# A change to a kernel

A Trainium2 kernel in raw Bass. Each change is traced through the code before it is run; then its result is given, and at the end why.

## The inputs

From the reference program:

~~~python
kernel_name = 'mk_adj_ffn_d1_adj_r2_1cf44f'
~~~

The reference program's inputs, by name, type and shape:

~~~text
x: float32 [32, 256, 128]
adj: float32 [256, 256]
L0_gnn_W_lin: float32 [128, 128]
L0_gnn_W_val: float32 [128, 128]
L0_gnn_a: float32 [4, 32]
L0_gnn_W_out: float32 [128, 128]
L0_gnn_src: int32 [256]
L0_gnn_dst: int32 [256]
L0_ffn_Wr: float32 [128, 8]
L0_ffn_br: float32 [8]
L0_ffn_W1: float32 [8, 128, 256]
L0_ffn_b1: float32 [8, 256]
L0_ffn_W2: float32 [8, 256, 128]
L0_ffn_b2: float32 [8, 128]
L0_ffn_gamma: float32 [128]
L0_ffn_beta: float32 [128]
~~~

## The kernel

This version passes the check below. Parts that the changes do not touch are left out, as marked.

~~~python
import concourse.bass as bass
from concourse import mybir
from contextlib import ExitStack
def gnn_moe_program(nc, x, adj, nets, a_col, router, experts, edges_row, edges_col, br, b2, gamma, beta, out):
    f32 = mybir.dt.float32
    f32r = mybir.dt.float32r
    i32 = mybir.dt.int32
    u32 = mybir.dt.uint32
    ALU = mybir.AluOpType
    ACT = mybir.ActivationFunctionType
    AX = mybir.AxisListType
    P = 128
    B, N, D = x.shape
    C = N // P
    E = edges_row.shape[1]
    K = E // P
    H = 4
    DH = D // H
    X = br.shape[0]
    F = (experts.shape[1] // X) // 2 // P * P
    FC = F // P
    EW = F + FC + FC * D
    TOP = 2
    ROWS = B * H
    G = 2
    NP = B // G
    T = G * C
    CAPACITY = float(-(-B * N * 5 // 4 // X))
    SLOPE = 0.2
    LN_EPS = 1e-5
    LOG_EPS = 1e-8
    LOW = -1e30
    ctx = ExitStack()
    with ctx:
        def sb(name, shape, dt=f32):
            return ctx.enter_context(nc.sbuf_tensor(name, shape, dt))
        def sem(name):
            return ctx.enter_context(nc.semaphore(name))
        x_sb = sb("x_sb", [P, B * N // P * D])
        v_sb = sb("v_sb", [P, B * K * D])
        uT_sb = v_sb
        nets_sb = sb("nets_sb", [P, 3 * D])
        experts_sb = sb("experts_sb", [P, X * EW])
        gamma_sb = sb("gamma_sb", [P, D])
        beta_sb = sb("beta_sb", [P, D])
        router_sb = sb("router_sb", [P, X])
        br_sb = sb("br_sb", [B, X])
        b2_sb = sb("b2_sb", [X, D])
        adj_sb = sb("adj_sb", [P, C * N])
        a_sb = sb("a_sb", [P, 1])
        a_heads = sb("a_heads", [P, H])
        ident = sb("ident", [P, P])
        ones = sb("ones", [P, P])
# ... lines 54 to 65 left out
        before = sb("before", [P, K * E])
        rank = sb("rank", [P, K])
        place = sb("place", [P, K * E])
        placed = sb("placed", [P, K * 2 * E])
# ... lines 70 to 72 left out
        target_of = sb("target_of", [P, C * E])
        gather = sb("gather", [P, C * 2 * E], f32r)
        spread = sb("spread", [P, K * N])
        target_hot = sb("target_hot", [P, K * N])
        adj_pick = sb("adj_pick", [P, K * N])
        log_adj = sb("log_adj", [P, K])
        same = sb("same", [P, E + 1])
        start_low = sb("start_low", [P, E])
        is_last = sb("is_last", [P, E])
        stats = sb("stats", [P, 2 * T * 6])
        mean_var = sb("mean_var", [P, 2 * T * 2])
        var_eps = sb("var_eps", [P, 2 * T])
        rstd = sb("rstd", [P, 2 * T])
        shift = sb("shift", [P, 2 * C])
        z = sb("z", [P, 2 * T * D])
        z_hi = sb("z_hi", [P, 2 * T * D], f32r)
        z_lo = sb("z_lo", [P, 2 * T * D], f32r)
        gathered = sb("gathered", [P, 2 * G * 2 * E])
        q_low = sb("q_low", [P, 2 * G * E])
        act_q = sb("act_q", [P, 2 * G * E])
        av = sb("av", [P, 2 * G * K * D])
        yT = sb("yT", [P, 2 * G * N])
# ... lines 95 to 102 left out
        seg_sum = sb("seg_sum", [ROWS, E])
        attn = sb("attn", [ROWS, E])
        attn_e = sb("attn_e", [P, K * ROWS])
        route = sb("route", [B, 24 * X])
        top_i = sb("top_i", [B, 8], u32)
        small = sb("small", [B, 16])
        spread_w = sb("spread_w", [B, B * 2 * TOP])
        dense_wT = sb("dense_wT", [X, B])
        weight_bc = sb("weight_bc", [P, B * 2 * TOP])
        offsets_i = sb("offsets_i", [P, B * TOP], i32)
        b2_mix = sb("b2_mix", [P, B])
        w1_sel = sb("w1_sel", [P, 2 * G * TOP * (F + FC)])
        w2_sel = sb("w2_sel", [P, 2 * G * TOP * FC * D])
        hT = sb("hT", [P, 2 * G * TOP * FC * N])
        sT = sb("sT", [P, 2 * G * N])
        y = z
        y_gamma = q_low
        y_beta = act_q
        psum = ctx.enter_context(nc.psum_tensor("psum", [P, 8 * 512], f32))
        banks = [psum[:, n * 512:(n + 1) * 512] for n in range(8)]
        XCH = 8
        s_edges, s_nets, s_adj, s_route_in, s_experts = (sem(n) for n in (
            "s_edges", "s_nets", "s_adj", "s_route_in", "s_experts"))
        s_x = [sem(f"s_x_in{n}") for n in range(XCH)]
        s_const, s_ident, s_prep, s_prep_pe, s_prep_act = (sem(n) for n in (
            "s_const", "s_ident", "s_prep", "s_prep_pe", "s_prep_act"))
        s_stats, s_mv, s_ve, s_rstd, s_z, s_zhi, s_zlo, s_G, s_gt, s_vp, s_vs, s_lr, s_e = (
            sem(n) for n in ("s_stats", "s_mv", "s_ve", "s_rstd", "s_z", "s_zhi", "s_zlo", "s_G", "s_gt",
                             "s_vp", "s_vs", "s_lr", "s_e"))
        s_sm, s_sm_pe, s_sm_act = sem("s_sm"), sem("s_sm_pe"), sem("s_sm_act")
        s_av, s_y, s_ys, s_o, s_x1, s_shift, s_u_dve, s_u_act, s_t, s_ut = (
            sem(n) for n in ("s_av", "s_y", "s_ys", "s_o", "s_x1", "s_shift", "s_u_dve", "s_u_act", "s_t", "s_ut"))
        s_rt, s_rt_pe, s_rt_act = sem("s_rt"), sem("s_rt_pe"), sem("s_rt_act")
        s_w1, s_w2, s_h, s_gelu, s_f, s_s, s_tr, s_yn, s_yg, s_yb, s_res, s_out = (
            sem(n) for n in ("s_w1", "s_w2", "s_h", "s_gelu", "s_f", "s_s", "s_tr", "s_yn", "s_yg", "s_yb",
                             "s_res", "s_out"))
        block = ctx.enter_context(nc.Block())
        def live(n):
            return not isinstance(n, int) or 0 <= n < NP
        def turns(eng, lag, turn):
            head = max(lag + lag % 2, 2)
            for i in range(head):
                turn(i, i % 2)
            with eng.Fori(head // 2, NP // 2) as j:
                turn(2 * j, 0)
                turn(2 * j + 1, 1)
            for i in range(NP, NP + lag):
                turn(i, i % 2)
        def cut(t, b, width, at=0, n=None):
            return t[:, bass.ds(b * width + at, width if n is None else n)]
        W_LIN, W_VAL, W_OUT = (nets_sb[:, n * D:(n + 1) * D] for n in range(3))
        def layer_norm_scale(pool, n, s, done):
            var = cut(mean_var, s, 2 * T).rearrange("p (t k) -> p t k", k=2)[:, :, 1]
            nc.gpsimd.tensor_tensor(cut(var_eps, s, T), var, ln_eps[:, :], ALU.add).then_inc(s_ve, 1)
            pool.wait_ge(s_ve, done + n + 1)
            nc.gpsimd.tensor_tensor(cut(rstd, s, T), cut(var_eps, s, T), minus_half[:, :],
                                    ALU.pow).then_inc(s_rstd, 1)
        def statistics(src, s):
            for t in range(T):
                last = nc.vector.bn_stats(cut(stats, s, T * 6, t * 6, 6), src[:, t * D:(t + 1) * D])
            last.then_inc(s_stats, 1)
        def means(s):
            for t in range(T):
                last = nc.vector.bn_aggr(cut(mean_var, s, T * 2, t * 2, 2), cut(stats, s, T * 6, t * 6, 6))
            last.then_inc(s_mv, 1)
        def normed(dst, src, s, slots, done):
            for t in slots:
                last = nc.vector.tensor_scalar(dst[:, t * D:(t + 1) * D], src[:, t * D:(t + 1) * D],
# ... lines 171 to 174 left out
        def _(sp):
            step = B // XCH
            def load_x(n):
                sp.dma_start(x_sb[:, n * step * C * D:(n + 1) * step * C * D]
                             .rearrange("p (b k) -> p b k", b=step),
                             x[n * step:(n + 1) * step].rearrange("b (p c) d -> p b (c d)", p=P)
                             ).then_inc(s_x[n], 16)
            sp.dma_start(edges_row_i[:], edges_row[0].partition_broadcast(P)).then_inc(s_edges, 16)
            sp.dma_start(edges_col_i[:], edges_col).then_inc(s_edges, 16)
            load_x(0)
            sp.dma_start(nets_sb[:], nets).then_inc(s_nets, 16)
            sp.dma_start(a_sb[:], a_col).then_inc(s_nets, 16)
            sp.dma_start(adj_sb[:].rearrange("p (c m) -> p c m", c=C),
                         adj.rearrange("(p c) m -> p c m", p=P)).then_inc(s_adj, 16)
            for n in range(1, XCH):
                load_x(n)
            sp.dma_start(router_sb[:], router).then_inc(s_route_in, 16)
            sp.dma_start(br_sb[:], br.partition_broadcast(B)).then_inc(s_route_in, 16)
            sp.dma_start(b2_sb[:], b2).then_inc(s_route_in, 16)
            sp.dma_start(gamma_sb[:], gamma.partition_broadcast(P)).then_inc(s_route_in, 16)
            sp.dma_start(beta_sb[:], beta.partition_broadcast(P)).then_inc(s_route_in, 16)
            sp.dma_start(experts_sb[:], experts).then_inc(s_experts, 16)
            with sp.Fori(0, NP) as n:
                sp.wait_ge(s_res, n + 1)
                sp.dma_start(out[bass.ds(n * G, G)].rearrange("b (p c) d -> p b (c d)", p=P),
                             cut(x_sb, n, T * D).rearrange("p (b k) -> p b k", b=G)).then_inc(s_out, 16)
            sp.wait_ge(s_out, 16 * NP)
        @block.gpsimd
        def _(pool):
# ... lines 204 to 209 left out
            nc.gpsimd.iota(node_row[:].rearrange("p (c n) -> p c n", c=C), [[1, C], [C, P]], base=0,
                           channel_multiplier=0, allow_small_or_imprecise_dtypes=True).then_inc(s_const, 1)
            nc.gpsimd.memset(ones[:], 1.0).then_inc(s_const, 1)
            nc.gpsimd.memset(minus_half[:], -0.5).then_inc(s_const, 1)
            nc.gpsimd.memset(ln_eps[:], LN_EPS).then_inc(s_const, 1)
            nc.gpsimd.memset(ident[:], 0.0).then_inc(s_ident, 1)
            pool.wait_ge(s_ident, 1)
            nc.gpsimd.affine_select(out=ident[:], in_=ident[:], compare_op=ALU.not_equal, fill=1.0, base=0,
                                    pattern=[[-1, P]], channel_multiplier=1).then_inc(s_ident, 1)
            pool.wait_ge(s_const, 7)
            def turn(n, s):
                pool.wait_ge(s_mv, n + 1)
                layer_norm_scale(pool, n, s, 0)
            turns(pool, 0, turn)
            def turn(n, s):
                pool.wait_ge(s_mv, NP + n + 1)
                if not isinstance(n, int) or n >= 2:
                    pool.wait_ge(s_u_act, n - 1)
                layer_norm_scale(pool, n, s, NP)
            turns(pool, 0, turn)
            pool.wait_ge(s_route_in, 16 * 5)
            def turn(i, r):
                if live(i):
                    pool.wait_ge(s_mv, 2 * NP + i + 1)
                    layer_norm_scale(pool, i, r, 2 * NP)
                if live(i - 1):
                    n, s = i - 1, (r + 1) % 2
                    pair = [cut(t, s, T * D).rearrange("p (t d) -> p t d", t=T) for t in (y, y_gamma, y_beta)]
                    pool.wait_ge(s_yn, n + 1)
                    nc.gpsimd.tensor_tensor(pair[1], pair[0], gamma_sb[:].unsqueeze(1).to_broadcast([P, T, D]),
                                            ALU.mult).then_inc(s_yg, 1)
                    pool.wait_ge(s_yg, n + 1)
                    nc.gpsimd.tensor_tensor(pair[2], pair[1], beta_sb[:].unsqueeze(1).to_broadcast([P, T, D]),
                                            ALU.add).then_inc(s_yb, 1)
            turns(pool, 1, turn)
        @block.scalar
        def _(act):
            nc.scalar.preload_act_table_set("natural_log_exp_and_others")
            act.wait_ge(s_prep, PREP_ADJ)
            nc.scalar.activation(log_adj[:], rank[:], ACT.Ln).then_inc(s_prep_act, 1)
            def turn(i, r):
                if live(i - 2):
                    n, s = i - 2, r
                    act.wait_ge(s_z, n + 1)
                    nc.scalar.copy(cut(z_hi, s, T * D), cut(z, s, T * D)).then_inc(s_zhi, 1)
                if live(i - 3):
                    n, s = i - 3, (r + 1) % 2
                    act.wait_ge(s_G, n + 1)
                    nc.scalar.copy(cut(gathered, s, G * 2 * E), psum[:, 2 * s * 512:(2 * s + G) * 512]
                                   ).then_inc(s_gt, 1)
                if live(i - 4):
                    n, s = i - 4, r
                    act.wait_ge(s_vp, n + 1)
                    nc.scalar.mul(cut(q_low, s, G * E), banks[4 + s], SLOPE)
                    nc.scalar.copy(cut(v_sb, n, G * K * D), banks[6]).then_inc(s_vs, 1)
            turns(act, 4, turn)
            act.wait_ge(s_sm, SM_SHIFTED)
            nc.scalar.activation(expo[:], shifted[:], ACT.Exp).then_inc(s_sm_act, 1)
            def turn(i, r):
                if live(i - 2):
                    n, s = i - 2, r
                    act.wait_ge(s_y, n + 1)
                    nc.scalar.copy(cut(yT, s, G * N), banks[s]).then_inc(s_ys, 1)
                if live(i - 7):
                    n, s = i - 7, (r + 1) % 2
                    act.wait_ge(s_t, n + 1)
                    for g in range(G):
                        last = nc.scalar.activation(cut(uT_sb, n, G * N, g * N, N),
                                                    banks[4 + s][:, g * N:(g + 1) * N], ACT.Copy,
                                                    accum_out=cut(usum, n, G, g, 1))
                    last.then_inc(s_ut, 1)
                if live(i - 5):
                    n, s = i - 5, (r + 1) % 2
                    act.wait_ge(s_shift, n + 1)
                    if isinstance(i, int) and i >= NP:
                        act.wait_ge(s_t, n - 1)
                    for c in range(C):
                        t = C + c
                        last = nc.scalar.activation(cut(u, s * T + t, D), cut(x_sb, n, T * D, t * D, D),
                                                    ACT.Identity, bias=cut(shift, s, C, c, 1),
                                                    scale=cut(rstd, s, T, t, 1))
                    last.then_inc(s_u_act, 1)
            turns(act, 7, turn)
            act.wait_ge(s_rt, RT_SHIFT1)
            nc.scalar.activation(route[:, 3 * X:4 * X], route[:, 2 * X:3 * X], ACT.Exp).then_inc(s_rt_act, 1)
            act.wait_ge(s_rt, RT_SHIFT2)
            nc.scalar.activation(route[:, 9 * X:10 * X], route[:, 8 * X:9 * X], ACT.Exp).then_inc(s_rt_act, 1)
            act.wait_ge(s_rt, RT_DIFF)
            nc.scalar.activation(small[:, 8:9], small[:, 7:8], ACT.Exp).then_inc(s_rt_act, 1)
            nc.scalar.preload_act_table(ACT.Gelu)
            def choose_w1(n, s, g):
                for k in range(TOP):
                    off = nc.scalar.value_load(offsets_i[0:1, bass.ds((n * G + g) * TOP + k, 1)],
                                               min_val=0, max_val=(X - 1) * EW)
                    last = nc.scalar.copy(cut(w1_sel, (s * G + g) * TOP + k, F + FC),
                                          experts_sb[:, bass.ds(off, F + FC)])
                last.then_inc(s_w1, 1)
            act.wait_ge(s_experts, 16)
            act.wait_ge(s_rt, RT_OFFSETS)
            for g in range(G):
                choose_w1(0, 0, g)
            def turn(n, s):
                for g in range(G):
                    act.wait_ge(s_h, G * n + g + 1)
                    for k in range(TOP):
                        for c in range(FC):
                            m = (s * G + g) * TOP + k
                            last = nc.scalar.activation(
                                cut(hT, m * FC + c, N), banks[2 * g + k][:, c * N:(c + 1) * N], ACT.Gelu,
                                bias=cut(w1_sel, m, F + FC, F + c, 1))
                    last.then_inc(s_gelu, 1)
                    if live(n + 1) and not (isinstance(n, int) and n == NP - 1):
                        choose_w1(n + 1, (s + 1) % 2, g)
            for n in range(2):
                turn(n, n)
            with act.Fori(1, NP // 2 - 1) as j:
# ... lines 326 to 330 left out
        def _(dve):
            prep = [0]
            def chain(ins, s, n, hold=True):
                n[0] += 1
                ins.then_inc(s, 1)
                if hold:
                    dve.wait_ge(s, n[0])
            dve.wait_ge(s_edges, 32)
            dve.wait_ge(s_const, 7)
            chain(nc.vector.tensor_copy(edges_col_f[:], edges_col_i[:]), s_prep, prep)
# ... lines 341 to 401 left out
            def turn(i, r):
                if live(i - 1):
                    dve.wait_ge(s_stats, i)
                if live(i - 2):
                    n, s = i - 2, r
                    dve.wait_ge(s_rstd, n + 1)
                    normed(cut(z, s, T * D), cut(x_sb, n, T * D), s, range(T), s_z)
                if live(i - 1):
                    means((r + 1) % 2)
                if live(i):
                    statistics(cut(x_sb, i, T * D), r)
                if live(i - 2):
                    n, s = i - 2, r
                    dve.wait_ge(s_zhi, n + 1)
                    nc.vector.tensor_tensor(cut(z_lo, s, T * D), cut(z, s, T * D),
                                            cut(z_hi, s, T * D).bitcast(f32), ALU.subtract).then_inc(s_zlo, 1)
                if live(i - 4):
                    n, s = i - 4, r
                    dve.wait_ge(s_vs, n + 1)
                    nc.vector.tensor_tensor(cut(act_q, s, G * E), banks[4 + s], cut(q_low, s, G * E),
                                            ALU.max).then_inc(s_lr, 1)
# ... lines 423 to 489 left out
            def col(n):
                return route[:, n * X:(n + 1) * X]
            def softmax(at, out_at, src, n_act):
# ... lines 493 to 498 left out
                chain(nc.vector.tensor_scalar(col(out_at + 2), col(out_at + 1), small[:, at + 2:at + 3], None,
                                              ALU.mult), s_rt, rt)
            dve.wait_ge(s_route_in, 16 * 5)
            dve.wait_ge(s_rt_pe, 1)
            chain(nc.vector.scalar_tensor_tensor(out=col(1), in0=banks[6][0:B, 0:X], scalar=1.0 / N,
                                                 in1=br_sb[:], op0=ALU.mult, op1=ALU.add), s_rt, rt)
            softmax(0, 2, col(1), 1)
            assert rt[0] == RT_PROBS
            dve.wait_ge(s_rt_pe, 2)
            chain(nc.vector.tensor_scalar(col(5), banks[7][0:B, 0:X], float(N), None, ALU.mult), s_rt, rt)
            chain(nc.vector.reciprocal(col(6), col(5)), s_rt, rt)
# ... lines 510 to 519 left out
            chain(nc.vector.tensor_scalar(small[:, 9:10], small[:, 8:9], 1.0, None, ALU.add), s_rt, rt)
            chain(nc.vector.reciprocal(small[:, 10:11], small[:, 9:10]), s_rt, rt)
            chain(nc.vector.tensor_tensor(small[:, 11:12], small[:, 10:11], small[:, 8:9], ALU.mult), s_rt, rt)
            chain(nc.vector.tensor_scalar(small[:, 12:12 + TOP], route[:, 12 * X:12 * X + TOP], float(EW), None,
                                          ALU.mult), s_rt, rt)
            chain(nc.vector.tensor_tensor(
                spread_w[:].rearrange("p (b q) -> p b q", q=2 * TOP),
                ident[0:B, 0:B].unsqueeze(2).to_broadcast([B, B, 2 * TOP]),
                small[:, 10:10 + 2 * TOP].unsqueeze(1).to_broadcast([B, B, 2 * TOP]), ALU.mult),
                s_rt, rt, False)
            for k in range(TOP):
                chain(nc.vector.tensor_scalar(col(13 + k), count_row[0:B, 0:X],
                                              route[:, 12 * X + k:12 * X + k + 1], small[:, 10 + k:11 + k],
                                              ALU.is_equal, ALU.mult), s_rt, rt, k == TOP - 1)
            chain(nc.vector.tensor_tensor(col(15), col(13), col(14), ALU.add), s_rt, rt, False)
            assert rt[0] == RT_DENSE
            dve.wait_ge(s_rt_pe, 4)
            chain(nc.vector.tensor_copy(dense_wT[:], banks[6][0:X, 0:B]), s_rt, rt, False)
            chain(nc.vector.tensor_copy(weight_bc[:], banks[7][:, 0:B * 2 * TOP]), s_rt, rt)
            assert rt[0] == RT_TURNED
            chain(nc.vector.tensor_copy(
                offsets_i[:].rearrange("p (b k) -> p b k", k=TOP),
                weight_bc[:].rearrange("p (b q) -> p b q", q=2 * TOP)[:, :, TOP:2 * TOP]), s_rt, rt)
            assert rt[0] == RT_OFFSETS
            dve.wait_ge(s_rt_pe, 5)
            chain(nc.vector.tensor_copy(b2_mix[:], banks[6][:, 0:B]), s_rt, rt)
            dve.wait_ge(s_experts, 16)
            def turn(i, r):
                if live(i - 3):
                    dve.wait_ge(s_tr, i - 3 + 1)
                if live(i - 2):
                    n, s = i - 2, r
                    dve.wait_ge(s_f, n + 1)
                    for g in range(G):
                        last = nc.vector.scalar_tensor_tensor(
                            out=cut(sT, s * G + g, N), in0=banks[4 + s][:, g * N:(g + 1) * N],
                            scalar=cut(b2_mix, n, G, g, 1), in1=cut(uT_sb, n, G * N, g * N, N),
                            op0=ALU.add, op1=ALU.add)
                    last.then_inc(s_s, 1)
                if live(i - 3):
                    statistics(banks[6 + (r + 1) % 2], (r + 1) % 2)
                    dve.wait_ge(s_stats, 2 * NP + i - 3 + 1)
                if live(i - 5):
                    n, s = i - 5, (r + 1) % 2
                    pair = cut(x_sb, n, T * D)
                    dve.wait_ge(s_yb, n + 1)
                    nc.vector.tensor_tensor(pair, cut(y_beta, s, T * D), pair, ALU.add).then_inc(s_res, 1)
                if live(i - 3):
                    means((r + 1) % 2)
                if live(i):
                    for m in range(G * TOP):
                        off = nc.vector.value_load(offsets_i[0:1, bass.ds(i * G * TOP + m, 1)],
                                                   min_val=0, max_val=(X - 1) * EW)
                        g, k = m // TOP, m % TOP
                        last = nc.vector.tensor_scalar(
                            cut(w2_sel, r * G * TOP + m, FC * D), experts_sb[:, bass.ds(off + F + FC, FC * D)],
                            cut(weight_bc, i, G * 2 * TOP, g * 2 * TOP + k, 1), None, ALU.mult)
                    last.then_inc(s_w2, 1)
                if live(i - 3):
                    n, s = i - 3, (r + 1) % 2
                    dve.wait_ge(s_rstd, 2 * NP + n + 1)
                    normed(cut(y, s, T * D), banks[6 + s], s, range(T), s_yn)
            turns(dve, 5, turn)
        @block.tensor
        def _(pe):
            def mm(out_, lhsT, rhs, start=True, stop=True):
                return nc.tensor.matmul(out_, lhsT, rhs, start=start, stop=stop)
            pe.wait_ge(s_prep, PREP_PLACED)
# ... lines 588 to 596 left out
            pe.wait_ge(s_prep, PREP_GATHER)
            pe.wait_ge(s_adj, 16)
            for k in range(K):
                for c in range(C):
# ... lines 601 to 604 left out
            def turn(i, r):
                if live(i - 2):
                    n, s = i - 2, r
                    pe.wait_ge(s_zlo, n + 1)
                    for g in range(G):
                        for c in range(C):
                            for part in (z_hi, z_lo):
                                last = mm(banks[2 * s + g], cut(part, s * T + g * C + c, D),
                                          cut(gather, c, 2 * E),
                                          c == 0 and part is z_hi, c == C - 1 and part is z_lo)
                    last.then_inc(s_G, 1)
                if live(i - 3):
                    n, s = i - 3, (r + 1) % 2
                    pe.wait_ge(s_gt, n + 1)
                    for g in range(G):
                        mm(banks[4 + s][:, g * E:(g + 1) * E], W_LIN, cut(gathered, s * G + g, 2 * E, 0, E))
                    if not isinstance(n, int) or n >= 1:
                        pe.wait_ge(s_vs, n)
                    for g in range(G):
                        for k in range(K):
                            last = mm(banks[6][:, (g * K + k) * D:(g * K + k + 1) * D],
                                      cut(gathered, s * G + g, 2 * E, E + k * P, P), W_VAL)
                    last.then_inc(s_vp, 1)
                if live(i - 4):
                    n, s = i - 4, r
                    pe.wait_ge(s_lr, n + 1)
                    for m in range(G * K):
                        last = mm(cut(banks[7], n, G * K * H, m * H, H), cut(act_q, s * G * K + m, P), a_heads[:])
                    last.then_inc(s_e, 1)
# ... lines 634 to 644 left out
            def turn(i, r):
                if live(i - 6):
                    n, s = i - 6, r
                    pe.wait_ge(s_u_dve, n + 1)
                    pe.wait_ge(s_u_act, n + 1)
                    for t in range(T):
                        last = nc.tensor.transpose(banks[4 + s][:, t * P:(t + 1) * P],
                                                   cut(u, s * T + t, D), ident[:])
                    last.then_inc(s_t, 1)
                if live(i - 1):
                    n, s = i - 1, (r + 1) % 2
                    pe.wait_ge(s_av, n + 1)
                    for g in range(G):
                        for k in range(K):
                            last = mm(banks[s][:, g * N:(g + 1) * N], cut(av, (s * G + g) * K + k, D),
                                      cut(spread, k, N), k == 0, k == K - 1)
                    last.then_inc(s_y, 1)
                if live(i - 2):
                    n, s = i - 2, r
                    pe.wait_ge(s_ys, n + 1)
                    if isinstance(n, int) and n == NP - 1:
                        pe.wait_ge(s_x1, n - 1)
                    for t in range(T):
                        last = mm(banks[2 + s][:, t * D:(t + 1) * D], cut(yT, s * T + t, P), W_OUT)
                    last.then_inc(s_o, 1)
            turns(pe, 6, turn)
            pe.wait_ge(s_route_in, 16 * 5)
            pe.wait_ge(s_ut, NP)
            mm(banks[6][0:B, 0:X], usum[:], router_sb[:]).then_inc(s_rt_pe, 1)
            pe.wait_ge(s_rt, RT_PROBS)
            mm(banks[7][0:B, 0:X], ones[0:B, 0:B], route[:, 4 * X:5 * X]).then_inc(s_rt_pe, 1)
            pe.wait_ge(s_rt, RT_DENSE)
            nc.tensor.transpose(banks[6][0:X, 0:B], route[:, 15 * X:16 * X], ident[0:B, 0:B]).then_inc(s_rt_pe, 1)
            mm(banks[7][:, 0:B * 2 * TOP], ones[0:B, :], spread_w[:]).then_inc(s_rt_pe, 1)
            pe.wait_ge(s_rt, RT_TURNED)
            mm(banks[6][:, 0:B], b2_sb[:], dense_wT[:]).then_inc(s_rt_pe, 1)
            pe.wait_ge(s_rt, RT_OFFSETS + 1)
            def turn(i, r):
                for g in range(G):
                    if live(i):
                        n, s = i, r
                        pe.wait_ge(s_w1, G * n + g + 1)
                        if not isinstance(n, int) or n >= 1:
                            pe.wait_ge(s_gelu, G * (n - 1) + g + 1)
                        for k in range(TOP):
                            for c in range(FC):
                                last = mm(banks[2 * g + k][:, c * N:(c + 1) * N],
                                          cut(w1_sel, (s * G + g) * TOP + k, F + FC, c * P, P),
                                          cut(uT_sb, n, G * N, g * N, N))
                        last.then_inc(s_h, 1)
                    if live(i - 2) and g == 0:
                        n, s = i - 2, r
                        pe.wait_ge(s_s, n + 1)
                        for t in range(T):
                            last = nc.tensor.transpose(banks[6 + s][:, t * P:(t + 1) * P],
                                                       cut(sT, s * T + t, P), ident[:])
                        last.then_inc(s_tr, 1)
                    if live(i - 1):
                        n, s = i - 1, (r + 1) % 2
                        if g == 0:
                            pe.wait_ge(s_w2, n + 1)
                        pe.wait_ge(s_gelu, G * n + g + 1)
                        for k in range(TOP):
                            for c in range(FC):
                                m = (s * G + g) * TOP + k
                                last = mm(banks[4 + s][:, g * N:(g + 1) * N], cut(w2_sel, m * FC + c, D),
                                          cut(hT, m * FC + c, N), k == 0 and c == 0,
                                          k == TOP - 1 and c == FC - 1)
                        if g == G - 1:
                            last.then_inc(s_f, 1)
            turns(pe, 2, turn)
PREP_PLACED = 12
PREP_GATHER = 22
PREP_ADJ = 34
SM_LOGITS = 2
SM_SHIFTED = 7
SM_ATTN = 12
RT_SHIFT1 = 3
RT_PROBS = 6
RT_SHIFT2 = 12
RT_DIFF = 18
RT_DENSE = 27
RT_TURNED = 29
RT_OFFSETS = 30
def kernel(**inputs):
    import numpy as np
    import concourse.bacc as bacc
    from concourse import mybir
    from concourse.bass_utils import run_bass_kernel_spmd
    get = {k: np.asarray(v) for k, v in inputs.items()}
    P = 128
    W1, b1, W2 = get["L0_ffn_W1"], get["L0_ffn_b1"], get["L0_ffn_W2"]
    X, D, F = W1.shape
    src, dst = get["L0_gnn_src"], get["L0_gnn_dst"]
    K = src.shape[0] // P
    arrays = {
        "x": get["x"],
        "adj": get["adj"],
        "nets": np.concatenate([get["L0_gnn_W_lin"].T, get["L0_gnn_W_val"].T, get["L0_gnn_W_out"].T], axis=1),
        "a_col": get["L0_gnn_a"].reshape(D, 1),
        "router": get["L0_ffn_Wr"],
        "experts": np.concatenate([W1.transpose(1, 0, 2), b1.reshape(X, F // P, P).transpose(2, 0, 1),
                                   W2.reshape(X, F // P, P, D).transpose(2, 0, 1, 3).reshape(P, X, -1)],
                                  axis=2).reshape(P, -1),
        "edges_row": src.reshape(1, -1),
        "edges_col": np.concatenate([src.reshape(K, P).T, dst.reshape(K, P).T], axis=1),
        "br": get["L0_ffn_br"],
        "b2": get["L0_ffn_b2"],
        "gamma": get["L0_ffn_gamma"],
        "beta": get["L0_ffn_beta"],
    }
    nc = bacc.Bacc("TRN2", target_bir_lowering=False, num_devices=1)
    given, args = {}, []
    for name, a in arrays.items():
        a = np.ascontiguousarray(a)
        given[f"in_{name}"] = a
        args.append(nc.dram_tensor(f"in_{name}", a.shape, mybir.dt.from_np(a.dtype), kind="ExternalInput").ap())
    args.append(nc.dram_tensor("out_y", get["x"].shape, mybir.dt.float32, kind="ExternalOutput").ap())
# ... lines 763 to 766 left out
~~~

## The check

Each version is built for the chip and then run in the instruction-level simulator with its race detector on. The run must end, and the outputs must be finite and agree with the reference within bounds. A version can fail by a data race, a semaphore race, a deadlock, NaN or inf, wrong values, a read of memory that it has not written, or a refusal by the build. The simulator fills memory that was never written with NaN and refuses most reads of bytes that still belong to an earlier tile.

## Change 1, to the kernel above

~~~diff
--- before.py
+++ after.py
@@ -1,7 +1,7 @@
 import concourse.bass as bass
 from concourse import mybir
 from contextlib import ExitStack
-def gnn_moe_program(nc, x, adj, nets, a_col, router, experts, edges_row, edges_col, br, b2, gamma, beta, out):
+def gnn_moe_program(nc, x, adj, nets, a_col, router, w1, w2, edges_row, edges_col, br, biases, gamma, beta, out):
     f32 = mybir.dt.float32
     f32r = mybir.dt.float32r
     i32 = mybir.dt.int32
@@ -9,6 +9,7 @@
     ALU = mybir.AluOpType
     ACT = mybir.ActivationFunctionType
     AX = mybir.AxisListType
+    ACTIVATION, VECTOR = mybir.EngineType.Activation, mybir.EngineType.DVE
     P = 128
     B, N, D = x.shape
     C = N // P
@@ -17,9 +18,10 @@
     H = 4
     DH = D // H
     X = br.shape[0]
-    F = (experts.shape[1] // X) // 2 // P * P
+    F = w1.shape[1] // X
     FC = F // P
-    EW = F + FC + FC * D
+    EW = F
+    assert EW == FC * D
     TOP = 2
     ROWS = B * H
     G = 2
@@ -40,12 +42,13 @@
         v_sb = sb("v_sb", [P, B * K * D])
         uT_sb = v_sb
         nets_sb = sb("nets_sb", [P, 3 * D])
-        experts_sb = sb("experts_sb", [P, X * EW])
+        w1_parts = sb("w1_parts", [P, 2 * X * EW], f32r)
+        w2_sb = sb("w2_sb", [P, X * EW])
         gamma_sb = sb("gamma_sb", [P, D])
         beta_sb = sb("beta_sb", [P, D])
         router_sb = sb("router_sb", [P, X])
         br_sb = sb("br_sb", [B, X])
-        b2_sb = sb("b2_sb", [X, D])
+        biases_sb = sb("biases_sb", [X, F + D])
         adj_sb = sb("adj_sb", [P, C * N])
         a_sb = sb("a_sb", [P, 1])
         a_heads = sb("a_heads", [P, H])
@@ -73,8 +76,7 @@
         target_of = sb("target_of", [P, C * E])
         gather = sb("gather", [P, C * 2 * E], f32r)
         spread = sb("spread", [P, K * N])
-        target_hot = sb("target_hot", [P, K * N])
-        adj_pick = sb("adj_pick", [P, K * N])
+        target_hot, adj_pick = placed[:, 0:K * N], before
         log_adj = sb("log_adj", [P, K])
         same = sb("same", [P, E + 1])
         start_low = sb("start_low", [P, E])
@@ -103,26 +105,27 @@
         seg_sum = sb("seg_sum", [ROWS, E])
         attn = sb("attn", [ROWS, E])
         attn_e = sb("attn_e", [P, K * ROWS])
-        route = sb("route", [B, 24 * X])
+        route = sb("route", [B, 18 * X])
         top_i = sb("top_i", [B, 8], u32)
         small = sb("small", [B, 16])
         spread_w = sb("spread_w", [B, B * 2 * TOP])
-        dense_wT = sb("dense_wT", [X, B])
+        expertT = sb("expertT", [X, (TOP + 1) * B])
         weight_bc = sb("weight_bc", [P, B * 2 * TOP])
         offsets_i = sb("offsets_i", [P, B * TOP], i32)
+        b1_sel = sb("b1_sel", [P, FC * TOP * B])
         b2_mix = sb("b2_mix", [P, B])
-        w1_sel = sb("w1_sel", [P, 2 * G * TOP * (F + FC)])
-        w2_sel = sb("w2_sel", [P, 2 * G * TOP * FC * D])
+        w1_sel = sb("w1_sel", [P, 2 * G * TOP * 2 * EW], f32r)
+        w2_sel = gathered
         hT = sb("hT", [P, 2 * G * TOP * FC * N])
-        sT = sb("sT", [P, 2 * G * N])
-        y = z
-        y_gamma = q_low
-        y_beta = act_q
+        sT = yT
+        w1_sb = hT
+        uT_hi, uT_lo = z_hi, z_lo
+        centred = q_low
         psum = ctx.enter_context(nc.psum_tensor("psum", [P, 8 * 512], f32))
         banks = [psum[:, n * 512:(n + 1) * 512] for n in range(8)]
         XCH = 8
-        s_edges, s_nets, s_adj, s_route_in, s_experts = (sem(n) for n in (
-            "s_edges", "s_nets", "s_adj", "s_route_in", "s_experts"))
+        s_edges, s_nets, s_adj, s_route_in, s_w1_in, s_w2_in = (sem(n) for n in (
+            "s_edges", "s_nets", "s_adj", "s_route_in", "s_w1_in", "s_w2_in"))
         s_x = [sem(f"s_x_in{n}") for n in range(XCH)]
         s_const, s_ident, s_prep, s_prep_pe, s_prep_act = (sem(n) for n in (
             "s_const", "s_ident", "s_prep", "s_prep_pe", "s_prep_act"))
@@ -133,9 +136,9 @@
         s_av, s_y, s_ys, s_o, s_x1, s_shift, s_u_dve, s_u_act, s_t, s_ut = (
             sem(n) for n in ("s_av", "s_y", "s_ys", "s_o", "s_x1", "s_shift", "s_u_dve", "s_u_act", "s_t", "s_ut"))
         s_rt, s_rt_pe, s_rt_act = sem("s_rt"), sem("s_rt_pe"), sem("s_rt_act")
-        s_w1, s_w2, s_h, s_gelu, s_f, s_s, s_tr, s_yn, s_yg, s_yb, s_res, s_out = (
-            sem(n) for n in ("s_w1", "s_w2", "s_h", "s_gelu", "s_f", "s_s", "s_tr", "s_yn", "s_yg", "s_yb",
-                             "s_res", "s_out"))
+        s_w1_hi, s_w1_lo, s_uhi, s_ulo, s_xb = (sem(n) for n in ("s_w1_hi", "s_w1_lo", "s_uhi", "s_ulo", "s_xb"))
+        s_w1, s_w2, s_h, s_gelu, s_f, s_s, s_tr, s_c, s_res, s_out = (
+            sem(n) for n in ("s_w1", "s_w2", "s_h", "s_gelu", "s_f", "s_s", "s_tr", "s_c", "s_res", "s_out"))
         block = ctx.enter_context(nc.Block())
         def live(n):
             return not isinstance(n, int) or 0 <= n < NP
@@ -150,6 +153,11 @@
                 turn(i, i % 2)
         def cut(t, b, width, at=0, n=None):
             return t[:, bass.ds(b * width + at, width if n is None else n)]
+        def load_offsets(engine, n):
+            _, values = nc.values_load_multi_w_load_instructions(
+                offsets_i[0:1, bass.ds(n * G * TOP, G * TOP)], engines=[engine], min_val=0, max_val=(X - 1) * EW,
+                skip_runtime_bounds_check_because="the offsets are clamped to the table where they are computed")
+            return values
         W_LIN, W_VAL, W_OUT = (nets_sb[:, n * D:(n + 1) * D] for n in range(3))
         def layer_norm_scale(pool, n, s, done):
             var = cut(mean_var, s, 2 * T).rearrange("p (t k) -> p t k", k=2)[:, :, 1]
@@ -190,10 +198,11 @@
                 load_x(n)
             sp.dma_start(router_sb[:], router).then_inc(s_route_in, 16)
             sp.dma_start(br_sb[:], br.partition_broadcast(B)).then_inc(s_route_in, 16)
-            sp.dma_start(b2_sb[:], b2).then_inc(s_route_in, 16)
+            sp.dma_start(biases_sb[:], biases).then_inc(s_route_in, 16)
             sp.dma_start(gamma_sb[:], gamma.partition_broadcast(P)).then_inc(s_route_in, 16)
             sp.dma_start(beta_sb[:], beta.partition_broadcast(P)).then_inc(s_route_in, 16)
-            sp.dma_start(experts_sb[:], experts).then_inc(s_experts, 16)
+            sp.dma_start(w1_sb[:, 0:X * EW], w1).then_inc(s_w1_in, 16)
+            sp.dma_start(w2_sb[:], w2).then_inc(s_w2_in, 16)
             with sp.Fori(0, NP) as n:
                 sp.wait_ge(s_res, n + 1)
                 sp.dma_start(out[bass.ds(n * G, G)].rearrange("b (p c) d -> p b (c d)", p=P),
@@ -221,6 +230,9 @@
                 pool.wait_ge(s_mv, n + 1)
                 layer_norm_scale(pool, n, s, 0)
             turns(pool, 0, turn)
+            pool.wait_ge(s_w1_hi, 1)
+            nc.gpsimd.tensor_tensor(w1_parts[:, X * EW:2 * X * EW], w1_sb[:, 0:X * EW],
+                                    w1_parts[:, 0:X * EW].bitcast(f32), ALU.subtract).then_inc(s_w1_lo, 1)
             def turn(n, s):
                 pool.wait_ge(s_mv, NP + n + 1)
                 if not isinstance(n, int) or n >= 2:
@@ -230,18 +242,17 @@
             pool.wait_ge(s_route_in, 16 * 5)
             def turn(i, r):
                 if live(i):
-                    pool.wait_ge(s_mv, 2 * NP + i + 1)
-                    layer_norm_scale(pool, i, r, 2 * NP)
-                if live(i - 1):
-                    n, s = i - 1, (r + 1) % 2
-                    pair = [cut(t, s, T * D).rearrange("p (t d) -> p t d", t=T) for t in (y, y_gamma, y_beta)]
-                    pool.wait_ge(s_yn, n + 1)
-                    nc.gpsimd.tensor_tensor(pair[1], pair[0], gamma_sb[:].unsqueeze(1).to_broadcast([P, T, D]),
-                                            ALU.mult).then_inc(s_yg, 1)
-                    pool.wait_ge(s_yg, n + 1)
-                    nc.gpsimd.tensor_tensor(pair[2], pair[1], beta_sb[:].unsqueeze(1).to_broadcast([P, T, D]),
-                                            ALU.add).then_inc(s_yb, 1)
-            turns(pool, 1, turn)
+                    pool.wait_ge(s_uhi, i + 1)
+                    nc.gpsimd.tensor_tensor(cut(uT_lo, r, G * N), cut(uT_sb, i, G * N),
+                                            cut(uT_hi, r, G * N).bitcast(f32), ALU.subtract).then_inc(s_ulo, 1)
+                if live(i - 4):
+                    pool.wait_ge(s_mv, 2 * NP + i - 4 + 1)
+                    layer_norm_scale(pool, i - 4, r, 2 * NP)
+                if live(i):
+                    pair = cut(x_sb, i, T * D).rearrange("p (t d) -> p t d", t=T)
+                    nc.gpsimd.tensor_tensor(pair, pair, beta_sb[:].unsqueeze(1).to_broadcast([P, T, D]),
+                                            ALU.add).then_inc(s_xb, 1)
+            turns(pool, 4, turn)
         @block.scalar
         def _(act):
             nc.scalar.preload_act_table_set("natural_log_exp_and_others")
@@ -263,6 +274,8 @@
                     nc.scalar.mul(cut(q_low, s, G * E), banks[4 + s], SLOPE)
                     nc.scalar.copy(cut(v_sb, n, G * K * D), banks[6]).then_inc(s_vs, 1)
             turns(act, 4, turn)
+            act.wait_ge(s_w1_in, 16)
+            nc.scalar.copy(w1_parts[:, 0:X * EW], w1_sb[:, 0:X * EW]).then_inc(s_w1_hi, 1)
             act.wait_ge(s_sm, SM_SHIFTED)
             nc.scalar.activation(expo[:], shifted[:], ACT.Exp).then_inc(s_sm_act, 1)
             def turn(i, r):
@@ -297,29 +310,37 @@
             act.wait_ge(s_rt, RT_DIFF)
             nc.scalar.activation(small[:, 8:9], small[:, 7:8], ACT.Exp).then_inc(s_rt_act, 1)
             nc.scalar.preload_act_table(ACT.Gelu)
-            def choose_w1(n, s, g):
+            def split_u(n, s):
+                nc.scalar.copy(cut(uT_hi, s, G * N), cut(uT_sb, n, G * N)).then_inc(s_uhi, 1)
+            def choose_w1(s, g, offsets):
                 for k in range(TOP):
-                    off = nc.scalar.value_load(offsets_i[0:1, bass.ds((n * G + g) * TOP + k, 1)],
-                                               min_val=0, max_val=(X - 1) * EW)
-                    last = nc.scalar.copy(cut(w1_sel, (s * G + g) * TOP + k, F + FC),
-                                          experts_sb[:, bass.ds(off, F + FC)])
+                    chosen = w1_parts[:].rearrange("p (h e) -> p h e", h=2)[:, :, bass.ds(offsets[g * TOP + k], EW)]
+                    last = nc.scalar.copy(cut(w1_sel, (s * G + g) * TOP + k, 2 * EW)
+                                          .rearrange("p (h e) -> p h e", h=2), chosen)
                 last.then_inc(s_w1, 1)
-            act.wait_ge(s_experts, 16)
+            split_u(0, 0)
+            act.wait_ge(s_w1_lo, 1)
             act.wait_ge(s_rt, RT_OFFSETS)
+            offsets = load_offsets(ACTIVATION, 0)
             for g in range(G):
-                choose_w1(0, 0, g)
+                choose_w1(0, g, offsets)
+            act.wait_ge(s_rt, RT_B1)
             def turn(n, s):
+                more = live(n + 1) and not (isinstance(n, int) and n == NP - 1)
+                offsets = load_offsets(ACTIVATION, n + 1) if more else None
                 for g in range(G):
                     act.wait_ge(s_h, G * n + g + 1)
                     for k in range(TOP):
                         for c in range(FC):
-                            m = (s * G + g) * TOP + k
                             last = nc.scalar.activation(
-                                cut(hT, m * FC + c, N), banks[2 * g + k][:, c * N:(c + 1) * N], ACT.Gelu,
-                                bias=cut(w1_sel, m, F + FC, F + c, 1))
+                                cut(hT, ((s * G + g) * TOP + k) * FC + c, N),
+                                banks[2 * g + k][:, c * N:(c + 1) * N], ACT.Gelu,
+                                bias=b1_sel[:, bass.ds(n * G + g + (c * TOP + k) * B, 1)])
                     last.then_inc(s_gelu, 1)
-                    if live(n + 1) and not (isinstance(n, int) and n == NP - 1):
-                        choose_w1(n + 1, (s + 1) % 2, g)
+                    if more:
+                        if g == 0:
+                            split_u(n + 1, (s + 1) % 2)
+                        choose_w1((s + 1) % 2, g, offsets)
             for n in range(2):
                 turn(n, n)
             with act.Fori(1, NP // 2 - 1) as j:
@@ -520,8 +541,8 @@
             chain(nc.vector.tensor_scalar(small[:, 9:10], small[:, 8:9], 1.0, None, ALU.add), s_rt, rt)
             chain(nc.vector.reciprocal(small[:, 10:11], small[:, 9:10]), s_rt, rt)
             chain(nc.vector.tensor_tensor(small[:, 11:12], small[:, 10:11], small[:, 8:9], ALU.mult), s_rt, rt)
-            chain(nc.vector.tensor_scalar(small[:, 12:12 + TOP], route[:, 12 * X:12 * X + TOP], float(EW), None,
-                                          ALU.mult), s_rt, rt)
+            chain(nc.vector.tensor_scalar(small[:, 12:12 + TOP], route[:, 12 * X:12 * X + TOP], float(EW),
+                                          float((X - 1) * EW), ALU.mult, ALU.min), s_rt, rt)
             chain(nc.vector.tensor_tensor(
                 spread_w[:].rearrange("p (b q) -> p b q", q=2 * TOP),
                 ident[0:B, 0:B].unsqueeze(2).to_broadcast([B, B, 2 * TOP]),
@@ -529,21 +550,26 @@
                 s_rt, rt, False)
             for k in range(TOP):
                 chain(nc.vector.tensor_scalar(col(13 + k), count_row[0:B, 0:X],
-                                              route[:, 12 * X + k:12 * X + k + 1], small[:, 10 + k:11 + k],
-                                              ALU.is_equal, ALU.mult), s_rt, rt, k == TOP - 1)
-            chain(nc.vector.tensor_tensor(col(15), col(13), col(14), ALU.add), s_rt, rt, False)
+                                              route[:, 12 * X + k:12 * X + k + 1], None,
+                                              ALU.is_equal), s_rt, rt, k == TOP - 1)
+            chain(nc.vector.tensor_scalar(col(16), col(13), small[:, 10:11], None, ALU.mult), s_rt, rt)
+            chain(nc.vector.scalar_tensor_tensor(out=col(15), in0=col(14), scalar=small[:, 11:12], in1=col(16),
+                                                 op0=ALU.mult, op1=ALU.add), s_rt, rt, False)
             assert rt[0] == RT_DENSE
-            dve.wait_ge(s_rt_pe, 4)
-            chain(nc.vector.tensor_copy(dense_wT[:], banks[6][0:X, 0:B]), s_rt, rt, False)
+            dve.wait_ge(s_rt_pe, 3)
             chain(nc.vector.tensor_copy(weight_bc[:], banks[7][:, 0:B * 2 * TOP]), s_rt, rt)
-            assert rt[0] == RT_TURNED
             chain(nc.vector.tensor_copy(
                 offsets_i[:].rearrange("p (b k) -> p b k", k=TOP),
-                weight_bc[:].rearrange("p (b q) -> p b q", q=2 * TOP)[:, :, TOP:2 * TOP]), s_rt, rt)
+                weight_bc[:].rearrange("p (b q) -> p b q", q=2 * TOP)[:, :, TOP:2 * TOP]), s_rt, rt, False)
             assert rt[0] == RT_OFFSETS
+            dve.wait_ge(s_rt_pe, 4)
+            chain(nc.vector.tensor_copy(expertT[:], banks[6][0:X, 0:(TOP + 1) * B]), s_rt, rt)
+            assert rt[0] == RT_TURNED
             dve.wait_ge(s_rt_pe, 5)
-            chain(nc.vector.tensor_copy(b2_mix[:], banks[6][:, 0:B]), s_rt, rt)
-            dve.wait_ge(s_experts, 16)
+            chain(nc.vector.tensor_copy(b1_sel[:], banks[7][:, 0:FC * TOP * B]), s_rt, rt, False)
+            assert rt[0] == RT_B1
+            chain(nc.vector.tensor_copy(b2_mix[:], banks[7][:, FC * TOP * B:(FC * TOP + 1) * B]), s_rt, rt)
+            dve.wait_ge(s_w2_in, 16)
             def turn(i, r):
                 if live(i - 3):
                     dve.wait_ge(s_tr, i - 3 + 1)
@@ -559,27 +585,36 @@
                 if live(i - 3):
                     statistics(banks[6 + (r + 1) % 2], (r + 1) % 2)
                     dve.wait_ge(s_stats, 2 * NP + i - 3 + 1)
-                if live(i - 5):
-                    n, s = i - 5, (r + 1) % 2
-                    pair = cut(x_sb, n, T * D)
-                    dve.wait_ge(s_yb, n + 1)
-                    nc.vector.tensor_tensor(pair, cut(y_beta, s, T * D), pair, ALU.add).then_inc(s_res, 1)
+                if live(i - 4):
+                    n, s = i - 4, r
+                    dve.wait_ge(s_rstd, 2 * NP + n + 1)
+                    dve.wait_ge(s_xb, n + 1)
+                    for t in range(T):
+                        tile = cut(x_sb, n, T * D, t * D, D)
+                        last = nc.vector.scalar_tensor_tensor(
+                            out=tile, in0=cut(centred, s * T + t, D), scalar=cut(rstd, s, T, t, 1), in1=tile,
+                            op0=ALU.mult, op1=ALU.add)
+                    last.then_inc(s_res, 1)
                 if live(i - 3):
                     means((r + 1) % 2)
                 if live(i):
+                    offsets = load_offsets(VECTOR, i)
                     for m in range(G * TOP):
-                        off = nc.vector.value_load(offsets_i[0:1, bass.ds(i * G * TOP + m, 1)],
-                                                   min_val=0, max_val=(X - 1) * EW)
                         g, k = m // TOP, m % TOP
                         last = nc.vector.tensor_scalar(
-                            cut(w2_sel, r * G * TOP + m, FC * D), experts_sb[:, bass.ds(off + F + FC, FC * D)],
+                            cut(w2_sel, r * G * TOP + m, FC * D), w2_sb[:, bass.ds(offsets[m], EW)],
                             cut(weight_bc, i, G * 2 * TOP, g * 2 * TOP + k, 1), None, ALU.mult)
                     last.then_inc(s_w2, 1)
                 if live(i - 3):
                     n, s = i - 3, (r + 1) % 2
-                    dve.wait_ge(s_rstd, 2 * NP + n + 1)
-                    normed(cut(y, s, T * D), banks[6 + s], s, range(T), s_yn)
-            turns(dve, 5, turn)
+                    dve.wait_ge(s_mv, 2 * NP + n + 1)
+                    for t in range(T):
+                        last = nc.vector.scalar_tensor_tensor(
+                            out=cut(centred, s * T + t, D), in0=banks[6 + s][:, t * D:(t + 1) * D],
+                            scalar=cut(mean_var, s, 2 * T, 2 * t, 1), in1=gamma_sb[:],
+                            op0=ALU.subtract, op1=ALU.mult)
+                    last.then_inc(s_c, 1)
+            turns(dve, 4, turn)
         @block.tensor
         def _(pe):
             def mm(out_, lhsT, rhs, start=True, stop=True):
@@ -673,24 +708,35 @@
             mm(banks[6][0:B, 0:X], usum[:], router_sb[:]).then_inc(s_rt_pe, 1)
             pe.wait_ge(s_rt, RT_PROBS)
             mm(banks[7][0:B, 0:X], ones[0:B, 0:B], route[:, 4 * X:5 * X]).then_inc(s_rt_pe, 1)
+            pe.wait_ge(s_rt, RT_SPREAD)
+            mm(banks[7][:, 0:B * 2 * TOP], ones[0:B, :], spread_w[:]).then_inc(s_rt_pe, 1)
             pe.wait_ge(s_rt, RT_DENSE)
-            nc.tensor.transpose(banks[6][0:X, 0:B], route[:, 15 * X:16 * X], ident[0:B, 0:B]).then_inc(s_rt_pe, 1)
-            mm(banks[7][:, 0:B * 2 * TOP], ones[0:B, :], spread_w[:]).then_inc(s_rt_pe, 1)
+            for m in range(TOP + 1):
+                last = nc.tensor.transpose(banks[6][0:X, m * B:(m + 1) * B], route[:, (13 + m) * X:(14 + m) * X],
+                                           ident[0:B, 0:B])
+            last.then_inc(s_rt_pe, 1)
             pe.wait_ge(s_rt, RT_TURNED)
-            mm(banks[6][:, 0:B], b2_sb[:], dense_wT[:]).then_inc(s_rt_pe, 1)
-            pe.wait_ge(s_rt, RT_OFFSETS + 1)
+            for c in range(FC):
+                mm(banks[7][:, c * TOP * B:(c + 1) * TOP * B], biases_sb[:, c * P:(c + 1) * P], expertT[:, 0:TOP * B])
+            mm(banks[7][:, FC * TOP * B:(FC * TOP + 1) * B], biases_sb[:, F:F + D],
+               expertT[:, TOP * B:(TOP + 1) * B]).then_inc(s_rt_pe, 1)
             def turn(i, r):
                 for g in range(G):
                     if live(i):
                         n, s = i, r
                         pe.wait_ge(s_w1, G * n + g + 1)
+                        if g == 0:
+                            pe.wait_ge(s_ulo, n + 1)
                         if not isinstance(n, int) or n >= 1:
                             pe.wait_ge(s_gelu, G * (n - 1) + g + 1)
                         for k in range(TOP):
                             for c in range(FC):
-                                last = mm(banks[2 * g + k][:, c * N:(c + 1) * N],
-                                          cut(w1_sel, (s * G + g) * TOP + k, F + FC, c * P, P),
-                                          cut(uT_sb, n, G * N, g * N, N))
+                                m = (s * G + g) * TOP + k
+                                for half, part in ((0, uT_hi), (0, uT_lo), (1, uT_hi)):
+                                    last = mm(banks[2 * g + k][:, c * N:(c + 1) * N],
+                                              cut(w1_sel, 2 * m + half, EW, c * P, P),
+                                              cut(part, s * G + g, N),
+                                              (half, part) == (0, uT_hi), half == 1)
                         last.then_inc(s_h, 1)
                     if live(i - 2) and g == 0:
                         n, s = i - 2, r
@@ -723,9 +769,11 @@
 RT_PROBS = 6
 RT_SHIFT2 = 12
 RT_DIFF = 18
-RT_DENSE = 27
-RT_TURNED = 29
+RT_SPREAD = 24
+RT_DENSE = 28
 RT_OFFSETS = 30
+RT_TURNED = 31
+RT_B1 = 32
 def kernel(**inputs):
     import numpy as np
     import concourse.bacc as bacc
@@ -743,13 +791,12 @@
         "nets": np.concatenate([get["L0_gnn_W_lin"].T, get["L0_gnn_W_val"].T, get["L0_gnn_W_out"].T], axis=1),
         "a_col": get["L0_gnn_a"].reshape(D, 1),
         "router": get["L0_ffn_Wr"],
-        "experts": np.concatenate([W1.transpose(1, 0, 2), b1.reshape(X, F // P, P).transpose(2, 0, 1),
-                                   W2.reshape(X, F // P, P, D).transpose(2, 0, 1, 3).reshape(P, X, -1)],
-                                  axis=2).reshape(P, -1),
+        "w1": W1.transpose(1, 0, 2).reshape(D, -1),
+        "w2": W2.reshape(X, F // P, P, D).transpose(2, 0, 1, 3).reshape(P, -1),
         "edges_row": src.reshape(1, -1),
         "edges_col": np.concatenate([src.reshape(K, P).T, dst.reshape(K, P).T], axis=1),
         "br": get["L0_ffn_br"],
-        "b2": get["L0_ffn_b2"],
+        "biases": np.concatenate([b1, get["L0_ffn_b2"]], axis=1),
         "gamma": get["L0_ffn_gamma"],
         "beta": get["L0_ffn_beta"],
     }
~~~

### Trace

1. Hunks in order.
- Signature, F, EW: `experts` becomes `w1`, `w2`; `EW = F`, with an assert.
- SBUF: new `w1_parts` (f32r), `w2_sb`, `biases_sb`, `expertT`, `b1_sel`; `w1_sel` becomes f32r and larger. `route` shrinks from 24X to 18X.
- Aliases: `target_hot`/`adj_pick` on `placed`/`before`, `w2_sel = gathered`, `sT = yT`, `w1_sb = hT`, `uT_hi, uT_lo = z_hi, z_lo`, `centred = q_low`.
- Semaphores: s_w1_in, s_w2_in, s_w1_hi, s_w1_lo, s_uhi, s_ulo, s_xb, s_c added; s_experts, s_yn, s_yg, s_yb removed.
- SP: new loads. Pool: W1 low part, u low part, scale lagging by 4, beta added to `x_sb`.
- ACT: W1 high part, `split_u`, two-half `choose_w1`, bias from `b1_sel`.
- DVE: clamp, one-hot columns, new copies, `centred`, final update, lag 4 instead of 5.
- PE: bias matmuls in bank 7, three-product f32r matmuls, reordered RT waits. Host arrays follow.

2. RT counts. The old assert gives RT_DENSE = 27 with DIFF at 18. Printed chains after 18 number eight, so the elided lines hold one more. The add, reciprocal and mult are then 20, 21, 22, clamp 23, `spread_w` 24 = RT_SPREAD, one-hots 25 and 26, col 16 at 27, col 15 at 28 = RT_DENSE. `weight_bc` is 29, `offsets_i` 30, `expertT` 31, `b1_sel` 32, `b2_mix` 33. All constants agree. On PE, `s_rt_pe` runs usum 1, probabilities 2, spread 3, transposes 4, biases 5, and DVE waits 3, 4, 5 in that order.

3. Banks 6 and 7. Does the bias matmul overwrite bank 7 before `weight_bc` is copied? PE waits RT_TURNED = 31, after 29. Several starting matmuls share bank 7; the Trainium skill's PSUM page says `first_mm` clears bits, not data, and each group is already complete. Is the removed `pe.wait_ge(s_rt, RT_OFFSETS + 1)` missed? The first later write to bank 6 follows `s_s >= 1`, which DVE raises after the held `b2_mix` copy. Banks 0 to 3 follow `s_w1`, raised after ACT has waited RT_OFFSETS.

4. Biases. Column `(c*TOP+k)*B + b` is written by chunk c against `expertT[:, 0:TOP * B]`; the reader uses `n * G + g + (c * TOP + k) * B`. These match, and ACT waits RT_B1 before the first Gelu.

5. W1. ACT copies the high half after `s_w1_in`, Pool subtracts after `s_w1_hi`, and `choose_w1` waits `s_w1_lo`. `hT` holds 8·FC·N columns against X·EW; with N = 256, FC = 2, X = 8 (sizes inferred) that is 4096 against 2048. The first Gelu write to hT follows the `s_w1_lo` wait, so Pool has finished with `w1_sb`. Index `2 * m + half` matches the two-half copy. The start flag is true only for `(0, uT_hi)`.

6. u parts. Trip 0: ACT splits, Pool answers `s_ulo` 1, PE waits it. For pair n+1, ACT overwrites the slot of n-1 after `s_h >= G*n+1`; PE had finished h(n-1), which itself waited `s_ulo >= n`, so Pool's read is over. Pool's write of `uT_lo` is ordered by `s_uhi`. Both matmul operands are f32r.

7. Deadlock? Pool turn i first supplies ulo for i, then waits means of i-4. DVE gives those in turn i-1, which needs `s_f` for i-3, raised in PE turn i-2, needing only ulo(i-2). The trip closes. In DVE turn i, rstd for i-4 comes from Pool turn i, whose means were made one DVE turn earlier. The last trips NP to NP+3 follow the same chain.

8. Space. With the sizes inferred above and E = 256, B = 32, D = 128, the changes are: experts +8128 bytes, w1_sel +8128, w2_sel -8192, sT -4096, the two adjacency buffers -4096, biases +1024, b1_sel +512, expertT +256, route -192. The net is +1472 bytes. The total cannot be formed, because allocations are left out.

9. Elided lines decide whether `placed` and `before` are dead when reused and whether route columns above 17 are touched. Nothing is claimed there. `gathered`, `yT` and `q_low` have their printed readers in earlier phases, long ordered through s_rt and s_rt_pe.

10. `mean_var` and `rstd`. Centring waits `s_mv`. Means for n at DVE turn n+3 overwrite the slot of n-2, whose rstd DVE waited in turn n+2; Pool's read was over by then. PE reuse of bank 6+s waits `s_s`, raised in DVE turn n+2, after the centring of n-2 in turn n+1.

11. `centred`: who orders its write before its read? DVE writes it at the end of turn n+3 with `last.then_inc(s_c, 1)` and reads it in turn n+4 as `in0=cut(centred, s * T + t, D)`. Both are DVE instructions. The Vector engine page says the DRAIN does not make a same-engine read-after-write safe; a semaphore is among the remedies. No printed line waits on `s_c`.
 - First use, i = 4, n = 0: before the read, turn 4 runs `statistics` for pair 1 and `dve.wait_ge(s_stats, 2 * NP + i - 3 + 1)`. That increment belongs to a DVE instruction issued after centring of pair 0. VectorE is strict FIFO, so the write is covered.
 - Middle trip i: the same wait, for pair i-3, covers centring of i-4.
 - Last trip, i = NP+3, n = NP-1: `live(i - 3)` is `live(NP)`, false, so both statistics and its wait disappear. The remaining waits are `s_rstd >= 3*NP` and `s_xb >= NP`.

12. Does `s_rstd` cover it? In turn NP+2 DVE runs means(NP-1), raising `s_mv` to 3·NP, then waits it, then centres. Pool needs only `s_mv` for the rstd, so its increment can precede the centring. `s_xb >= NP` comes from Pool turn NP-1 and is unrelated. The T centring writes are thus followed by T reads of the same bytes with no wait tied to the writes.

13. Could intervening DVE work help? None lies between the last centring instruction and the first update in turn NP+3. Slot 3 is at least three instructions from its read, but no semaphore orders any of the four, and the kernel elsewhere waits between such pairs, as at `s_stats` and `s_mv`.

14. Weighing. Hand-offs across engines, counts and shapes hold in the printed code. The unordered write and read of `centred` for the final pair exists on every schedule, and values would probably come out right in simulated time, so the race detector is what should report it. Lesser risks are SBUF space and the elided uses of aliased buffers. The forecast is a data race on `centred` in the last DVE turn.

Verdict before the run: it fails with a data race (chance of passing: 24 in 100).

### Result

The version failed with a data race.

~~~text
RaceCondition: Single-core race (core 0)
READ(q_low) without proper synchronization with prior op WRITE(q_low) which is DVE instruction #861, but this READ is only synchronized with DVE instructions through #860.
Prior Instruction I-2050 : DVE TensorScalarPtr wait:S[s_mv]>=48 out=[dt.float32@q_low_set+512:[[1024, 128], [1, 128]]] in=[dt.float32@psum_set+3584:[[4096, 128], [1, 128]], dt.float32@mean_var_set+8:[[16, 128], [1, 1]], dt.float32@gamma_sb_set:[[128, 128], [1, 128]]] op0=AluOpType.subtract reverse0=False op1=AluOpType.mult reverse1=False apply_transpose=False is_tensor_scalar_addr=False is_scalar_tensor_tensor=True is_tensor_tensor_scan=False negate_second_output=False 
Current Instruction I-2056 : DVE TensorScalarPtr wait:S[s_xb]>=16 out=[dt.float32@x_sb_set+7680:[[8192, 128], [1, 128]]] in=[dt.float32@q_low_set+512:[[1024, 128], [1, 128]], dt.float32@rstd_set+4:[[8, 128], [1, 1]], dt.float32@x_sb_set+7680:[[8192, 128], [1, 128]]] op0=AluOpType.mult reverse0=False op1=AluOpType.add reverse1=False apply_transpose=False is_tensor_scalar_addr=False is_scalar_tensor_tensor=True is_tensor_tensor_scan=False negate_second_output=False 
~~~

## Trying a fix

Steps 11 to 13 found it. I-2050 is the first centring write of pair 15 into `q_low` (`centred`, slot 1, offset 512). I-2056 is its first update, held only by `s_xb` >= 16 and synchronized through #860, one short of #861. The read needs a wait on `s_c`.

~~~diff
--- before.py
+++ after.py
@@ -590,4 +590,5 @@
                     dve.wait_ge(s_rstd, 2 * NP + n + 1)
                     dve.wait_ge(s_xb, n + 1)
+                    dve.wait_ge(s_c, n + 1)
                     for t in range(T):
                         tile = cut(x_sb, n, T * D, t * D, D)
~~~

Centring of pair n raises `s_c` to n + 1 in turn n + 3, on the last of its T writes, and the update in turn n + 4 now waits for it. The increment precedes the wait in DVE order, so no deadlock arises, and no storage is added. The run had already reached the last DVE turn, so little remains hidden: the final updates, the output DMA and the comparison of values. A pass is likely. Chance of passing: 93 in 100.

The patched version passed the check.

The run confirms that a wait on `s_c` cures the fault for the check; the patched version was not run on a chip. The cause's "held only by `s_xb` >= 16" is false: `dve.wait_ge(s_rstd, 2 * NP + n + 1)` also stands before the update. The wait is needed only for the last pair. In earlier turns the wait on `s_stats` already covers the centring, so it adds no order there.

## Why change 1 failed

By the Trainium skill's Vector engine page, same-engine order on VectorE does not make a write visible. Before the change Pool, not DVE, read the normed result, after `s_yn`, and DVE read Pool's `y_beta` after `s_yb`.

That page also measured one intervening DVE op as enough. Three other centring or update instructions lie between each write and its read, so a chip is likely unharmed; this was not run.

On a chip. Only the checker objects to this; by the code and the pages no harm to the result on a chip follows (not run).

The trace in hindsight. Steps 11 and 12 decided it: the wait on `s_stats` vanishes at i = NP+3, and `s_rstd` can precede the centring.

Step 7 is false where it says PE turn i-2 is "needing only ulo(i-2)": that turn also waits on `s_w1`, `s_gelu`, `s_s` and `s_w2`. The chain still ends, as the patched version's run shows.

Step 11 cites the page's remedies but leaves out the one intervening DVE op, which bears on the chip. Steps 5 and 8 rested on an inferred X = 8, and step 2 on one chain in left-out lines. Step 9's open doubts about reused buffers, and the space total, are settled for the check by the patched version.

To carry over. When a pipelined VectorE loop writes a buffer in one turn and reads it in the next, find the wait that covers the pair and check that it still runs in the drain turns, where its `live(...)` guard may be false. A semaphore that is incremented but never waited on orders nothing.
